# A change to a kernel

A Trainium2 kernel in Tile. Each change is traced through the code before it is run; then its result is given, and at the end why.

## The inputs

From the reference program:

~~~python
kernel_name = 'mk_decoder_preln_d1_seqx_r4_e0f460'
~~~

The reference program's inputs, by name, type and shape:

~~~text
x: float32 [16, 256, 512]
ctx_2048: float32 [16, 256, 512]
L0_attn_q_w: float32 [512, 512]
L0_attn_q_b: float32 [512]
L0_attn_k_w: float32 [512, 512]
L0_attn_k_b: float32 [512]
L0_attn_v_w: float32 [512, 512]
L0_attn_v_b: float32 [512]
L0_attn_o_w: float32 [512, 512]
L0_attn_o_b: float32 [512]
L0_xattn_ssm_kernel: float32 [32, 512]
L0_xattn_D: float32 [32]
L0_ffn_w_gate_up: float32 [2816, 512]
L0_ffn_w_down: float32 [512, 1408]
~~~

## The kernel

This version passes the check below. Lines that stand in the diff are not repeated here, as marked.

~~~python
from contextlib import ExitStack
import concourse.bass as bass
import concourse.tile as tile
from concourse import mybir
from concourse.masks import make_identity
from concourse._compat import with_exitstack
F32 = mybir.dt.float32
F32R = mybir.dt.float32r
BF16 = mybir.dt.bfloat16
F16 = mybir.dt.float16
I32 = mybir.dt.int32
AF = mybir.ActivationFunctionType
ALU = mybir.AluOpType
AX = mybir.AxisListType
PSUM = bass.MemoryType.PSUM
DRAM = bass.MemoryType.DRAM
LN_EPS = 1e-5
Q_EPS = 1e-8
QMAX = 127.0
RND = 12582912.0
NEG = -1.0e30
EXPMASK = 0x7F800000
def ap(base, off, dims):
    return bass.AP(base.tensor, base.offset + off, [list(base.ap[0])] + [list(d) for d in dims])
@with_exitstack
def kernel_body(
    ctx: ExitStack,
    tc: tile.TileContext,
    x, ctxt, q_w, q_b, k_w, k_b, v_w, v_b, o_w, o_b, ssm, dskip, w_gu, w_dn, out,
):
    nc = tc.nc
    NB, S, D = x.shape
    H = 16
    HD = D // H
    SCALE = float(HD) ** -0.5
    I = w_dn.shape[1]
    CH = ssm.shape[0]
    HB = 8
    NHF = NB // HB
    NCG = 4
    NKV = 288
    P = 128
    KC = D // P
    IC = I // P
    dram = ctx.enter_context(tc.tile_pool(name="dram", bufs=1, space=DRAM))
    cst = ctx.enter_context(tc.tile_pool(name="cst", bufs=1))
    def dtile(shape, dt, name):
        return dram.tile(shape, dt, tag=name, name=name)
    x1_d = dtile([NB, S, D], F32, "x1_d")
    kv_d = [[dtile([P, 4, 2, NKV], F16, f"kv_d{f}_{h}") for h in range(CH)] for f in range(NHF)]
    rs_d = dtile([NHF, NCG, P, 4], F32, "rs_d")
    pad_d = dtile([CH, 2, P, 640], F16, "pad_d")
    sg_d = dtile([CH, 1], F32, "sg_d")
    w1_d = dtile([KC, P, 2 * I], BF16, "w1_d")
    w2_d = dtile([IC, P, D], BF16, "w2_d")
    sw1_d = dtile([2 * I, 1], F32, "sw1_d")
    sw2_d = dtile([D, 1], F32, "sw2_d")
    idf = cst.tile([P, P], F32, name="idf")
    make_identity(nc, idf)
    idb = cst.tile([P, P], BF16, name="idb")
    nc.vector.tensor_copy(idb, idf)
    maskf = cst.tile([P, P], F32, name="maskf")
    nc.gpsimd.memset(maskf, 0.0)
    nc.gpsimd.affine_select(
        out=maskf, in_=maskf, compare_op=ALU.is_ge, fill=NEG, base=0,
        pattern=[[-1, P]], channel_multiplier=1,
    )
    maskb = cst.tile([P, P], BF16, name="maskb")
    nc.vector.tensor_copy(maskb, maskf)
    mhalf = cst.tile([P, 4], F32, name="mhalf")
    nc.gpsimd.memset(mhalf, -0.5)
    rnd = cst.tile([P, 1], F32, name="rnd")
    nc.gpsimd.memset(rnd, RND)
    def tokens(t, f, c, j):
        return bass.AP(t.tensor, t.offset + ((f * HB + j) * S + 64 * c) * D,
                       [[D, 64], [2 * S * D, 4], [1, D]])
    def layernorm_stats(pool, src, n, nm):
        st = pool.tile([P, n, 6], F32, tag="ln_st", name=f"st_{nm}")
        mv = pool.tile([P, n, 2], F32, tag="ln_mv", name=f"mv_{nm}")
        for i in range(n):
            nc.vector.bn_stats(st[:, i, :], src[:, i, :])
            nc.vector.bn_aggr(mv[:, i, :], st[:, i, :])
        r = pool.tile([P, n], F32, tag="ln_r", name=f"r_{nm}")
        nc.vector.tensor_scalar(r, mv[:, :, 1], LN_EPS, None, ALU.add)
        nc.gpsimd.tensor_tensor(r, r, mhalf[:, :n], ALU.pow)
        return mv, r
    with ExitStack() as ph:
        wp = ph.enter_context(tc.tile_pool(name="wp", bufs=1))
        ldp = ph.enter_context(tc.tile_pool(name="ldp", bufs=2))
        ap1 = ph.enter_context(tc.tile_pool(name="ap1", bufs=1))
# ... lines 91 to 101 stand in the diff
            nc.sync.dma_start(wl, w.rearrange("(o p) i -> p o i", p=P))
            hi = wp.tile([P, KC, D], F32R, name=f"w{nm}_hi")
            lo = wp.tile([P, KC, D], F32R, name=f"w{nm}_lo")
            for kc in range(KC):
                pt = pj(f"w{nm}{kc}")
                for oc in range(KC):
                    nc.tensor.transpose(pt[:, oc * P:(oc + 1) * P], wl[:, oc, kc * P:(kc + 1) * P], idf)
                if nm == "q":
                    nc.scalar.activation(hi[:, kc, :], pt, AF.Copy, scale=SCALE)
                    nc.vector.scalar_tensor_tensor(
                        lo[:, kc, :], pt, SCALE, hi[:, kc, :].bitcast(F32), ALU.mult, ALU.subtract)
                else:
                    nc.scalar.copy(hi[:, kc, :], pt)
                    nc.vector.tensor_tensor(lo[:, kc, :], pt, hi[:, kc, :].bitcast(F32), ALU.subtract)
            wT[nm] = (hi, lo)
        bq = wp.tile([P, KC], F32, name="bq")
        bk = wp.tile([P, KC], F32, name="bk")
        bv = wp.tile([P, KC], F32, name="bv")
        for t, src in ((bq, q_b), (bk, k_b), (bv, v_b)):
            nc.sync.dma_start(t, src.rearrange("(c p) -> p c", p=P))
        nc.vector.tensor_scalar(bq, bq, SCALE, None, ALU.mult)
        def mm3(ps, lh, ll, rh, rl, first, last):
            nc.tensor.matmul(ps, lh, rh, start=first, stop=False)
            nc.tensor.matmul(ps, lh, rl, start=False, stop=False)
            nc.tensor.matmul(ps, ll, rh, start=False, stop=last)
        brow = wp.tile([P, D], F32, name="brow")
        ob = ldp.tile([P, D], F32, tag="row", name="ob")
        nc.sync.dma_start(ob, bass.AP(o_b.tensor, o_b.offset, [[0, P], [1, D]]))
        pb = pj("brow")
        for kc in range(KC):
            vh = ldp.tile([P, P], F32R, tag="vh", name=f"vh{kc}")
            vl = ldp.tile([P, P], F32R, tag="vl", name=f"vl{kc}")
            vbc = bv[:, kc:kc + 1].to_broadcast([P, P])
            nc.vector.tensor_copy(vh, vbc)
# ... lines 136 to 142 stand in the diff
            xn = ap2.tile([P, 2, D], F32, tag="xn", bufs=1, name=f"xn{b}")
# ... lines 144 to 149 stand in the diff
                pt = pj(f"xT{b}_{c2}")
                for c in range(2):
                    for t in range(2):
                        nc.tensor.transpose(
                            pt[:, c * S + t * P: c * S + (t + 1) * P],
                            xn[:, t, (2 * c2 + c) * P:(2 * c2 + c + 1) * P], idf)
                p3 = pt.rearrange("p (c s) -> p c s", c=2)
# ... lines 157 to 260 stand in the diff
                    mm3(po, ah[:, kc, t * P:(t + 1) * P], al[:, kc, t * P:(t + 1) * P],
# ... lines 262 to 268 stand in the diff
                nc.sync.dma_start(ct[64 * j:64 * j + 64, :, :],
                                  tokens(ctxt, f, c, j))
            sm = kvp.tile([P, 4, 4], F32, tag="sm", bufs=2, name=f"sm{f}_{c}")
            nc.vector.tensor_reduce(sm[:, 0, :], ct, op=ALU.max, axis=AX.X, apply_absolute_value=True)
            nc.vector.tensor_scalar(sm[:, 0, :], sm[:, 0, :], 2.0 ** -100, None, ALU.max)
            si = sm.bitcast(I32)
            nc.vector.tensor_scalar(si[:, 1, :], si[:, 0, :], EXPMASK, None, ALU.bitwise_and)
            nc.vector.tensor_scalar(si[:, 2, :], si[:, 1, :], -1, (127 + 127 + 6) << 23, ALU.mult, ALU.add)
            nc.vector.tensor_scalar(si[:, 3, :], si[:, 1, :], 6 << 23, None, ALU.subtract)
            nc.sync.dma_start(rs_d[f, c], sm[:, 3, :])
# ... lines 279 to 293 stand in the diff
                nc.gpsimd.tensor_tensor(
                    ap(p, 0, [[NKV, 4], [64, 4], [1, 64]]),
                    ap(kT, o, [[96, 4], [0, 4], [1, 64]]),
                    ap(kT, o, [[96, 4], [8, 4], [1, 64]]), ALU.mult)
                nc.gpsimd.tensor_tensor(
                    p[:, :, 256:NKV],
                    ap(kT, o, [[96, 4], [1, 32]]),
                    ap(kT, o + 32, [[96, 4], [1, 32]]), ALU.mult)
                nc.scalar.copy(kv[:, :, 0, :], p)
                nc.gpsimd.tensor_tensor(kv[:, :, 1, :], p, kv[:, :, 0, :], ALU.subtract)
                nc.sync.dma_start(kv_d[f][8 * c + h], kv)
        kr = ldp.tile([CH, 512], F32, tag="row", name="kr")
        kd = ldp.tile([CH, 4], F32, tag="kd", bufs=1, name="kd")
        nc.sync.dma_start(kr, ssm)
        nc.sync.dma_start(kd[:, 0:1], dskip.rearrange("(h o) -> h o", o=1))
        nc.vector.tensor_tensor(kr[:, 0:1], kr[:, 0:1], kd[:, 0:1], ALU.add)
        nc.vector.tensor_reduce(kd[:, 0:1], kr, op=ALU.max, axis=AX.X, apply_absolute_value=True)
        nc.vector.tensor_scalar(kd[:, 0:1], kd[:, 0:1], 2.0 ** -100, None, ALU.max)
        kdi = kd.bitcast(I32)
        nc.vector.tensor_scalar(kdi[:, 1:2], kdi[:, 0:1], EXPMASK, None, ALU.bitwise_and)
        nc.vector.tensor_scalar(kdi[:, 2:3], kdi[:, 1:2], -1, (127 + 127 + 14) << 23, ALU.mult, ALU.add)
        nc.vector.tensor_scalar(kdi[:, 3:4], kdi[:, 1:2], 14 << 23, None, ALU.subtract)
        nc.sync.dma_start(sg_d, kd[:, 3:4])
        nc.vector.tensor_scalar(kr, kr, kd[:, 2:3], None, ALU.mult)
        pad = ldp.tile([CH, 2, 640], F16, tag="row", name="pad")
        nc.vector.memset(pad, 0.0)
        nc.vector.tensor_copy(pad[:, 0, 127:639], kr)
        nc.vector.tensor_tensor(pad[:, 1, 127:639], kr, pad[:, 0, 127:639], ALU.subtract)
        for j in range(2):
            nc.sync.dma_start(pad_d[:, j, :, :], ap(pad, j * 640, [[0, P], [1, 640]]))
        def quantise_rows(src, width, s_dst, nm):
            w = ldp.tile([P, width], F32, tag="wl", bufs=1, name=f"qw_{nm}")
            nc.sync.dma_start(w, src)
            s = ldp.tile([P, 2], F32, tag="qs", name=f"qs_{nm}")
            nc.vector.tensor_reduce(s[:, 0:1], w, op=ALU.max, axis=AX.X, apply_absolute_value=True)
            nc.vector.tensor_scalar(s[:, 0:1], s[:, 0:1], 1.0 / QMAX, Q_EPS, ALU.mult, ALU.max)
            nc.vector.reciprocal(s[:, 1:2], s[:, 0:1])
            nc.sync.dma_start(s_dst, s[:, 0:1])
            nc.scalar.activation(w, w, AF.Identity, bias=rnd, scale=s[:, 1:2])
# ... lines 333 to 339 stand in the diff
            nc.vector.tensor_scalar(q, pt.rearrange("p (c o) -> p c o", c=KC), RND, None, ALU.subtract)
            nc.sync.dma_start(w1_d[:, :, rt * P:(rt + 1) * P].rearrange("c p o -> p c o"), q)
        def weights_dn(rt):
# ... lines 343 to 349 stand in the diff
                nc.vector.tensor_scalar(
# ... lines 351 to 371 stand in the diff
        ff = ph.enter_context(tc.tile_pool(name="ff", bufs=2))
        ps_c = ph.enter_context(tc.tile_pool(name="ps_c", bufs=2, space=PSUM))
        ps_t = ph.enter_context(tc.tile_pool(name="ps_t", bufs=2, space=PSUM))
        ps_f = ph.enter_context(tc.tile_pool(name="ps_f", bufs=3, space=PSUM))
        ps_d = ph.enter_context(tc.tile_pool(name="ps_d", bufs=1, space=PSUM))
        def tr(nm):
            return ps_t.tile([P, 512], F32, tag="tr", name=f"tr_{nm}")
        w1 = fw.tile([P, KC, 2 * I], BF16, name="w1")
        nc.sync.dma_start(w1, w1_d.rearrange("c p o -> p c o"))
        w2 = fw.tile([P, IC, D], BF16, name="w2")
        nc.sync.dma_start(w2, w2_d.rearrange("c p o -> p c o"))
        sw1 = fw.tile([P, 2 * I], F32, name="sw1")
        nc.sync.dma_start(sw1, bass.AP(sw1_d.tensor, sw1_d.offset, [[0, P], [1, 2 * I]]))
        sw2 = fw.tile([P, D], F32, name="sw2")
        nc.sync.dma_start(sw2, bass.AP(sw2_d.tensor, sw2_d.offset, [[0, P], [1, D]]))
        sgt = fw.tile([P, NCG], F32, name="sgt")
        for c in range(NCG):
            for j in range(2):
                nc.sync.dma_start(
                    sgt[64 * j:64 * j + 64, c:c + 1],
                    bass.AP(sg_d.tensor, sg_d.offset + 8 * c, [[1, 8], [0, 8], [1, 1]]))
        UW = 5 * 64 + 3 * 88
        us = []
        for j in range(2):
            u = fw.tile([P, 4, UW], F32, name=f"u{j}")
# ... lines 397 to 403 stand in the diff
            rs = cv.tile([P, 4], F32, tag="rs", name=f"rs{f}_{c}")
            nc.sync.dma_start(rs, rs_d[f, c])
            mv, r = layernorm_stats(cv, x1, 4, f"b{f}_{c}")
            nc.gpsimd.tensor_tensor(r, r, rs, ALU.mult)
            nc.vector.tensor_scalar(r, r, sgt[:, c:c + 1], None, ALU.mult)
            qT = cv.tile([P, 8, 4, 12, HB], F32, tag="qT", bufs=1, name=f"qT{f}_{c}")
            qs = []
            for bp in range(4):
                q = cv.tile([P, D], F32, tag="q", bufs=4, name=f"bq{f}_{c}_{bp}")
                nc.vector.tensor_scalar(q, x1[:, bp, :], mv[:, bp, 0:1], r[:, bp:bp + 1],
                                        ALU.subtract, ALU.mult)
                qs.append(q)
            for li in range(4):
                pt = tr(f"q{f}_{c}_{li}")
                for bp in range(4):
                    nc.tensor.transpose(pt[:, bp * P:(bp + 1) * P], qs[bp][:, li * P:(li + 1) * P], idf)
                nc.scalar.copy(ap(qT, li * 96, [[1, HB], [384, 8], [8, 8]]),
# ... lines 421 to 428 stand in the diff
                T = cv.tile([P, 2, 512], F16, tag="T", bufs=2, name=f"T{f}_{hh}")
                nc.sync.dma_start(T, bass.AP(pad_d.tensor, pad_d.offset + hh * 2 * P * 640 + 127,
                                             [[639, P], [P * 640, 2], [1, 512]]))
                u = us[h % 2]
                for li in range(4):
                    pc = ps_c.tile([P, 512], F32, tag="c", name=f"c{f}_{hh}_{li}")
                    reg = pc[:, :NKV]
                    for mi in range(li + 1):
                        d = (li - mi) * P
                        nc.tensor.matmul(reg, T[:, 0, d:d + P], kv[:, mi, 0, :], start=mi == 0, stop=False)
                        nc.tensor.matmul(reg, T[:, 0, d:d + P], kv[:, mi, 1, :], start=False, stop=False)
                        nc.tensor.matmul(reg, T[:, 1, d:d + P], kv[:, mi, 0, :], start=False, stop=mi == li)
                    qo = h * 384 + li * 96
                    uo = li * UW
                    nc.vector.tensor_tensor(
                        ap(u, uo, [[64, 4], [1, 64]]), ap(pc, 0, [[64, 4], [1, 64]]),
                        ap(qT, qo, [[8, 4], [1, 64]]), ALU.mult)
                    nc.vector.tensor_tensor(
                        ap(u, uo + 256, [[32, 2], [1, 32]]), ap(pc, 256, [[0, 2], [1, 32]]),
                        ap(qT, qo + 32, [[32, 2], [1, 32]]), ALU.mult)
                    nc.vector.tensor_tensor(
                        ap(u, uo + 320 + 8, [[96, 3], [1, 64]]), ap(pc, 64, [[64, 3], [1, 64]]),
                        ap(qT, qo, [[0, 3], [1, 64]]), ALU.mult)
                o = ap(oT, 8 * h, [[512, 4], [1, 8], [64, 8]])
                g = nc.gpsimd
                g.tensor_tensor(vs, ap(u, 320, [[UW, 4], [1, 88]]), ap(u, 408, [[UW, 4], [1, 88]]), ALU.add)
                g.tensor_tensor(vs, vs, ap(u, 496, [[UW, 4], [1, 88]]), ALU.add)
                g.tensor_tensor(vs[:, :, 0:24], vs[:, :, 0:24], vs[:, :, 64:88], ALU.add)
                a = ap(u, 0, [[UW, 4], [1, 128]])
                g.tensor_tensor(a, a, ap(u, 128, [[UW, 4], [1, 128]]), ALU.add)
                a = ap(u, 0, [[UW, 4], [1, 64]])
                g.tensor_tensor(a, a, ap(u, 64, [[UW, 4], [1, 64]]), ALU.add)
# ... lines 461 to 476 stand in the diff
            nc.vector.tensor_scalar(xn, xt, mv[:, 0, 0:1], r, ALU.subtract, ALU.mult)
            s = ff.tile([P, 8], F32, tag="s", name=f"s{nm}")
            nc.vector.tensor_reduce(s[:, 0:1], xn, op=ALU.max, axis=AX.X, apply_absolute_value=True)
            nc.vector.tensor_scalar(s[:, 0:1], s[:, 0:1], 1.0 / QMAX, Q_EPS, ALU.mult, ALU.max)
            nc.vector.reciprocal(s[:, 1:2], s[:, 0:1])
            nc.scalar.activation(xn, xn, AF.Identity, bias=rnd, scale=s[:, 1:2])
            pt = tr(f"x{nm}")
            for kc in range(KC):
# ... lines 485 to 492 stand in the diff
                    nc.tensor.matmul(pg[:, :NW], xq[:, kc, :], w1[:, kc, n * NW:(n + 1) * NW],
                                     start=kc == 0, stop=kc == KC - 1)
                nc.vector.tensor_tensor(g1[:, n * NW:(n + 1) * NW], pg[:, :NW],
# ... lines 496 to 501 stand in the diff
                for kc in range(KC):
                    nc.tensor.matmul(pg[:, :NW], xq[:, kc, :], w1[:, kc, I + n * NW:I + (n + 1) * NW],
                                     start=kc == 0, stop=kc == KC - 1)
                nc.vector.tensor_tensor(hp[:, n * NW:(n + 1) * NW], pg[:, :NW],
                                        g1[:, n * NW:(n + 1) * NW], ALU.mult)
            nc.vector.tensor_reduce(s[:, 2:3], hp, op=ALU.max, axis=AX.X, apply_absolute_value=True)
            nc.vector.tensor_scalar(s[:, 2:3], s[:, 2:3], s[:, 0:1], 1.0 / QMAX, ALU.mult, ALU.mult)
            nc.vector.tensor_scalar(s[:, 2:3], s[:, 2:3], Q_EPS, None, ALU.max)
# ... lines 510 to 523 stand in the diff
            o1 = ff.tile([P, D], F32, tag="o1", name=f"o1{nm}")
            nc.vector.scalar_tensor_tensor(o1, pd, s[:, 2:3], sw2, ALU.mult, ALU.mult)
# ... lines 526 to 536 stand in the diff
    "L0_ffn_w_gate_up", "L0_ffn_w_down",
]
_OUTS = [((16, 256, 512), "float32")]
def kernel(**inputs):
    import numpy as _np
    import concourse.bacc as _bacc
    import concourse.tile as _tile
    from concourse import mybir as _mybir
    from concourse.bass_utils import run_bass_kernel_spmd as _run
    nc = _bacc.Bacc("TRN2", target_bir_lowering=False, num_devices=1)
    arrays, args = {}, []
    for name in _INS:
        a = _np.ascontiguousarray(inputs[name])
        arrays[f"in_{name}_dram"] = a
        args.append(nc.dram_tensor(f"in_{name}_dram", a.shape, _mybir.dt.from_np(a.dtype), kind="ExternalInput").ap())
    for i, (shape, dtype) in enumerate(_OUTS):
        dt = _mybir.dt.from_np(_np.dtype(dtype))
        args.append(nc.dram_tensor(f"out_{i}_dram", shape, dt, kind="ExternalOutput").ap())
    with _tile.TileContext(nc) as tc:
        kernel_body(tc, *args)
    r = _run(nc, [arrays], core_ids=[0])
    got = tuple(r.results[0][f"out_{i}_dram"] for i in range(len(_OUTS)))
    return got[0]
~~~

## The check

Each version is built for the chip and then run in the instruction-level simulator with its race detector on. The run must end, and the outputs must be finite and agree with the reference within bounds. A version can fail by a data race, a semaphore race, a deadlock, NaN or inf, wrong values, a read of memory that it has not written, or a refusal by the build. The simulator fills memory that was never written with NaN and refuses most reads of bytes that still belong to an earlier tile. Tile gives a tile its slot at its first write; tiles of one tag take their slots in the order in which the code first writes them, while other ready work may be reordered; a deadlock over slots is found when the kernel is built.

## Change 1, to the kernel above

~~~diff
--- before.py
+++ after.py
@@ -91,11 +91,14 @@
         ap2 = ph.enter_context(tc.tile_pool(name="ap2", bufs=2))
         kvp = ph.enter_context(tc.tile_pool(name="kvp", bufs=1))
         ps_pj = ph.enter_context(tc.tile_pool(name="ps_pj", bufs=2, space=PSUM))
-        ps_s = ph.enter_context(tc.tile_pool(name="ps_s", bufs=3, space=PSUM))
+        ps_sd = ph.enter_context(tc.tile_pool(name="ps_sd", bufs=1, space=PSUM))
+        ps_s = ph.enter_context(tc.tile_pool(name="ps_s", bufs=2, space=PSUM))
         ps_pt = ph.enter_context(tc.tile_pool(name="ps_pt", bufs=2, space=PSUM))
         ps_av = ph.enter_context(tc.tile_pool(name="ps_av", bufs=1, space=PSUM))
         def pj(nm):
             return ps_pj.tile([P, 512], F32, tag="pj", name=f"pj_{nm}")
+        def sd(nm):
+            return ps_sd.tile([P, 512], F32, tag="sd", name=f"sd_{nm}")
         wT = {}
         for nm, w in (("v", v_w), ("q", q_w), ("k", k_w), ("o", o_w)):
             wl = ldp.tile([P, KC, D], F32, tag="wl", bufs=1, name=f"wl_{nm}")
@@ -136,7 +139,9 @@
             nc.vector.tensor_tensor(vl, vbc, vh.bitcast(F32), ALU.subtract)
             mm3(pb, vh, vl, wT["o"][0][:, kc, :], wT["o"][1][:, kc, :], kc == 0, kc == KC - 1)
         nc.vector.tensor_tensor(brow, pb, ob, ALU.add)
-        def attention(b):
+        xts, xhl, vts, lins, ahl = {}, {}, {}, {}, {}
+        stks, prs = {}, {}
+        def norm(b):
             xt = ap2.tile([P, 2, D], F32, tag="xt", name=f"xt{b}")
             nc.sync.dma_start(xt, x[b].rearrange("(t p) d -> p t d", p=P))
             mv, r = layernorm_stats(ap2, xt, 2, f"a{b}")
@@ -144,6 +149,10 @@
             for t in range(2):
                 nc.vector.tensor_scalar(
                     xn[:, t, :], xt[:, t, :], mv[:, t, 0:1], r[:, t:t + 1], ALU.subtract, ALU.mult)
+            nc.gpsimd.tensor_tensor(xt, xt, ap(brow, 0, [[0, 2], [1, D]]), ALU.add)
+            xts[b] = (xt, xn)
+        def turn(b):
+            xn = xts[b][1]
             xh = ap2.tile([P, KC, S], F32R, tag="xh", bufs=1, name=f"xh{b}")
             xl = ap2.tile([P, KC, S], F32R, tag="xl", bufs=1, name=f"xl{b}")
             for c2 in range(KC // 2):
@@ -157,104 +166,119 @@
                 sl = slice(2 * c2, 2 * c2 + 2)
                 nc.scalar.copy(xh[:, sl, :], p3)
                 nc.vector.tensor_tensor(xl[:, sl, :], p3, xh[:, sl, :].bitcast(F32), ALU.subtract)
-            nc.gpsimd.tensor_tensor(xt, xt, ap(brow, 0, [[0, 2], [1, D]]), ALU.add)
-            v = ap2.tile([P, 2, D], F32, tag="v", bufs=1, name=f"v{b}")
-            for t in range(2):
-                pv = pj(f"v{b}_{t}")
+            xhl[b] = (xh, xl)
+        def values(b, t):
+            xh, xl = xhl[b]
+            if t == 0:
+                vts[b] = ap2.tile([P, 2, D], F32, tag="v", name=f"v{b}")
+            pv = pj(f"v{b}_{t}")
+            for kc in range(KC):
+                mm3(pv, xh[:, kc, t * P:(t + 1) * P], xl[:, kc, t * P:(t + 1) * P],
+                    wT["v"][0][:, kc, :], wT["v"][1][:, kc, :], kc == 0, kc == KC - 1)
+            nc.scalar.copy(vts[b][:, t, :], pv)
+        def project(b, g):
+            xh, xl = xhl[b]
+            gs = slice(g * P, (g + 1) * P)
+            pq = pj(f"qk{b}_{g}")
+            qkhl = ap2.tile([P, 4, S], F32R, tag="qkhl", name=f"qkhl{b}_{g}")
+            for j, nm in enumerate(("q", "k")):
                 for kc in range(KC):
-                    mm3(pv, xh[:, kc, t * P:(t + 1) * P], xl[:, kc, t * P:(t + 1) * P],
-                        wT["v"][0][:, kc, :], wT["v"][1][:, kc, :], kc == 0, kc == KC - 1)
-                nc.scalar.copy(v[:, t, :], pv)
-            linv = ap2.tile([P, 2, H], F32, tag="linv", name=f"linv{b}")
-            ah = ap1.tile([P, KC, S], F32R, tag="ah", name=f"ah{b}")
-            al = ap1.tile([P, KC, S], F32R, tag="al", name=f"al{b}")
-            for g in range(KC):
-                gs = slice(g * P, (g + 1) * P)
-                pq = pj(f"qk{b}_{g}")
-                qkhl = ap2.tile([P, 4, S], F32R, tag="qkhl", name=f"qkhl{b}_{g}")
-                for j, (nm, bias) in enumerate((("q", bq), ("k", bk))):
-                    reg = pq[:, j * S:(j + 1) * S]
-                    for kc in range(KC):
-                        mm3(reg, wT[nm][0][:, kc, gs], wT[nm][1][:, kc, gs],
-                            xh[:, kc, :], xl[:, kc, :], kc == 0, kc == KC - 1)
-                for j, (nm, bias) in enumerate((("q", bq), ("k", bk))):
-                    reg = pq[:, j * S:(j + 1) * S]
-                    th, tl = qkhl[:, 1 + j, :], qkhl[:, 3 * j, :]
-                    nc.scalar.activation(th, reg, AF.Identity, bias=bias[:, g:g + 1])
-                    nc.vector.scalar_tensor_tensor(
-                        tl, reg, bias[:, g:g + 1], th.bitcast(F32), ALU.add, ALU.subtract)
-                qk_d = dram.tile([4, P, S], F32, tag="qk_d", bufs=4, name=f"qk_d{b}_{g}")
-                nc.sync.dma_start(qk_d.rearrange("n p s -> p n s"), qkhl.bitcast(F32))
-                stk = ap2.tile([96, 2, 4, S], F32R, tag="st", name=f"st{b}_{g}")
-                def stack(r3, first, n, src):
-                    nc.sync.dma_start(
-                        stk[32 * r3:32 * r3 + 32].rearrange("r j h s -> r (j h) s")[:, 4 * first:4 * first + 4 * n, :].bitcast(F32),
-                        bass.AP(qk_d.tensor, qk_d.offset + src * P * S, [[S, 32], [32 * S, 4 * n], [1, S]]))
-                stack(0, 0, 2, 1)
-                stack(1, 0, 1, 1)
-                stack(1, 1, 1, 3)
-                stack(2, 0, 1, 0)
-                stack(2, 1, 1, 2)
-                nmax = ap2.tile([P, 2, 4], F32, tag="nmax", name=f"nmax{b}_{g}")
-                lsum = ap2.tile([P, 2, 4], F32, tag="lsum", name=f"lsum{b}_{g}")
-                p0 = ap2.tile([P, 4, P], F32, tag="p0", name=f"p0{b}_{g}")
-                p1 = ap2.tile([P, 4, S], F32, tag="p1", name=f"p1{b}_{g}")
-                for qc in range(2):
-                    nk = P * (qc + 1)
-                    pr = p0 if qc == 0 else p1
-                    for h2 in range(2):
-                        ps = ps_s.tile([P, 2, S], F32, tag="s", name=f"s{b}_{g}_{qc}_{h2}")
-                        for hh in range(2):
-                            h = 2 * h2 + hh
-                            nc.tensor.matmul(
-                                ps[:, hh, :], stk[:, 0, h, qc * P:(qc + 1) * P], stk[:, 1, h, :],
-                                start=True, stop=False)
-                            nc.tensor.matmul(
-                                ps[:, hh, qc * P:(qc + 1) * P], idb, maskb, start=False, stop=True)
-                        nc.vector.tensor_reduce(
-                            nmax[:, qc, 2 * h2:2 * h2 + 2], ps[:, :, :nk], op=ALU.max, axis=AX.X, negate=True)
-                        for hh in range(2):
-                            h = 2 * h2 + hh
-                            nc.scalar.activation(
-                                pr[:, h, :], ps[:, hh, :nk], AF.Exp,
-                                bias=nmax[:, qc, h:h + 1], accum_out=lsum[:, qc, h:h + 1])
-                nc.vector.reciprocal(linv[:, :, 4 * g:4 * g + 4], lsum)
-                t0 = ap2.tile([P, 4, S], F32, tag="t0", name=f"t0{b}_{g}")
-                t1 = ap2.tile([P, 4, P], F32, tag="t1", name=f"t1{b}_{g}")
+                    mm3(pq[:, j * S:(j + 1) * S], wT[nm][0][:, kc, gs], wT[nm][1][:, kc, gs],
+                        xh[:, kc, :], xl[:, kc, :], kc == 0, kc == KC - 1)
+            for j, bias in enumerate((bq, bk)):
+                reg = pq[:, j * S:(j + 1) * S]
+                th, tl = qkhl[:, 1 + j, :], qkhl[:, 3 * j, :]
+                nc.scalar.activation(th, reg, AF.Identity, bias=bias[:, g:g + 1])
+                nc.vector.scalar_tensor_tensor(
+                    tl, reg, bias[:, g:g + 1], th.bitcast(F32), ALU.add, ALU.subtract)
+            qk_d = dram.tile([4, P, S], F32, tag="qk_d", bufs=4, name=f"qk_d{b}_{g}")
+            nc.sync.dma_start(qk_d.rearrange("n p s -> p n s"), qkhl.bitcast(F32))
+            stk = ap2.tile([96, 2, 4, S], F32R, tag="st", name=f"st{b}_{g}")
+            def stack(r3, first, n, src):
+                nc.sync.dma_start(
+                    stk[32 * r3:32 * r3 + 32].rearrange("r j h s -> r (j h) s")[:, 4 * first:4 * first + 4 * n, :].bitcast(F32),
+                    bass.AP(qk_d.tensor, qk_d.offset + src * P * S, [[S, 32], [32 * S, 4 * n], [1, S]]))
+            stack(0, 0, 2, 1)
+            stack(1, 0, 1, 1)
+            stack(1, 1, 1, 3)
+            stack(2, 0, 1, 0)
+            stack(2, 1, 1, 2)
+            stks[b, g] = stk
+        def scores(b, g):
+            stk = stks.pop((b, g))
+            if g == 0:
+                lins[b] = ap2.tile([P, 2, H], F32, tag="linv", name=f"linv{b}")
+            nmax = ap2.tile([P, 2, 4], F32, tag="nmax", name=f"nmax{b}_{g}")
+            lsum = ap2.tile([P, 2, 4], F32, tag="lsum", name=f"lsum{b}_{g}")
+            p0 = ap2.tile([P, 4, P], F32, tag="p0", name=f"p0{b}_{g}")
+            p1 = ap2.tile([P, 4, S], F32, tag="p1", name=f"p1{b}_{g}")
+            for qc in range(2):
+                nk = P * (qc + 1)
+                pr = p0 if qc == 0 else p1
                 for h2 in range(2):
-                    pt = ps_pt.tile([P, 2, S], F32, tag="pt", name=f"pt{b}_{g}_{h2}")
+                    ps = ps_s.tile([P, 2, S], F32, tag="s", name=f"s{b}_{g}_{qc}_{h2}")
                     for hh in range(2):
                         h = 2 * h2 + hh
-                        nc.tensor.transpose(pt[:, hh, 0:P], p0[:, h, :], idf)
-                        nc.tensor.transpose(pt[:, hh, P:S], p1[:, h, 0:P], idf)
-                    if h2 == 0:
-                        nc.scalar.copy(t0[:, 2 * h2:2 * h2 + 2, :], pt)
-                    else:
-                        nc.vector.tensor_copy(t0[:, 2 * h2:2 * h2 + 2, :], pt)
-                pt = ps_pt.tile([P, 4, P], F32, tag="pt", name=f"pt{b}_{g}_2")
-                for h in range(4):
-                    nc.tensor.transpose(pt[:, h, :], p1[:, h, P:S], idf)
-                nc.vector.tensor_copy(t1, pt)
-                pa = ps_av.tile([P, 2, S], F32, tag="av", name=f"av{b}_{g}")
-                lb = ap2.tile([P, 2, P], F32, tag="lb", bufs=1, name=f"lb{b}_{g}")
-                nc.gpsimd.tensor_copy(ap(lb, 0, [[P, 2], [32, 4], [1, 32]]),
-                                      ap(linv, 4 * g, [[H, 2], [1, 4], [0, 32]]))
-                for qc in range(2):
-                    nc.tensor.transpose(pa[:, 1, qc * P:(qc + 1) * P], lb[:, qc, :], idf)
-                for h in range(4):
-                    c0 = g * P + h * HD
-                    nc.tensor.matmul(pa[32 * h:32 * h + 32, 0, :], v[:, 0, c0:c0 + HD], t0[:, h, :],
-                                     start=True, stop=False, tile_position=(0, 32 * h))
-                for h in range(4):
-                    c0 = g * P + h * HD
-                    nc.tensor.matmul(pa[32 * h:32 * h + 32, 0, P:S], v[:, 1, c0:c0 + HD], t1[:, h, :],
-                                     start=False, stop=True, tile_position=(0, 32 * h))
-                lt = ap2.tile([P, S], F32, tag="lt", bufs=1, name=f"lt{b}_{g}")
-                nc.scalar.copy(lt, pa[:, 1, :])
-                at = ap2.tile([P, S], F32, tag="at", bufs=1, name=f"at{b}_{g}")
-                nc.vector.tensor_tensor(at, pa[:, 0, :], lt, ALU.mult)
-                nc.scalar.copy(ah[:, g, :], at)
-                nc.gpsimd.tensor_tensor(al[:, g, :], at, ah[:, g, :].bitcast(F32), ALU.subtract)
+                        nc.tensor.matmul(
+                            ps[:, hh, :], stk[:, 0, h, qc * P:(qc + 1) * P], stk[:, 1, h, :],
+                            start=True, stop=False)
+                        nc.tensor.matmul(
+                            ps[:, hh, qc * P:(qc + 1) * P], idb, maskb, start=False, stop=True)
+                    nc.vector.tensor_reduce(
+                        nmax[:, qc, 2 * h2:2 * h2 + 2], ps[:, :, :nk], op=ALU.max, axis=AX.X, negate=True)
+                    for hh in range(2):
+                        h = 2 * h2 + hh
+                        nc.scalar.activation(
+                            pr[:, h, :], ps[:, hh, :nk], AF.Exp,
+                            bias=nmax[:, qc, h:h + 1], accum_out=lsum[:, qc, h:h + 1])
+            nc.vector.reciprocal(lins[b][:, :, 4 * g:4 * g + 4], lsum)
+            prs[b, g] = (p0, p1)
+        def weigh(b, g):
+            p0, p1 = prs.pop((b, g))
+            v, linv = vts[b], lins[b]
+            if g == 0:
+                ahl[b] = (ap1.tile([P, KC, S], F32R, tag="ah", name=f"ah{b}"),
+                          ap1.tile([P, KC, S], F32R, tag="al", name=f"al{b}"))
+            ah, al = ahl[b]
+            lb = ap2.tile([P, 2, P], F32, tag="lb", bufs=1, name=f"lb{b}_{g}")
+            nc.gpsimd.tensor_scalar(ap(lb, 0, [[P, 2], [32, 4], [1, 32]]),
+                                    ap(linv, 4 * g, [[H, 2], [1, 4], [0, 32]]), 1.0, None, ALU.mult)
+            t0 = ap2.tile([P, 4, S], F32, tag="t0", name=f"t0{b}_{g}")
+            t1 = ap2.tile([P, 4, P], F32, tag="t1", name=f"t1{b}_{g}")
+            for h2 in range(2):
+                pt = ps_pt.tile([P, 2, S], F32, tag="pt", name=f"pt{b}_{g}_{h2}")
+                for hh in range(2):
+                    h = 2 * h2 + hh
+                    nc.tensor.transpose(pt[:, hh, 0:P], p0[:, h, :], idf)
+                    nc.tensor.transpose(pt[:, hh, P:S], p1[:, h, 0:P], idf)
+                if h2 == 0:
+                    nc.scalar.copy(t0[:, 2 * h2:2 * h2 + 2, :], pt)
+                else:
+                    nc.vector.tensor_copy(t0[:, 2 * h2:2 * h2 + 2, :], pt)
+            pt = ps_pt.tile([P, 4, P], F32, tag="pt", name=f"pt{b}_{g}_2")
+            for h in range(4):
+                nc.tensor.transpose(pt[:, h, :], p1[:, h, P:S], idf)
+            nc.vector.tensor_copy(t1, pt)
+            pa = ps_av.tile([P, 2, S], F32, tag="av", name=f"av{b}_{g}")
+            for qc in range(2):
+                nc.tensor.transpose(pa[:, 1, qc * P:(qc + 1) * P], lb[:, qc, :], idf)
+            for h in range(4):
+                c0 = g * P + h * HD
+                nc.tensor.matmul(pa[32 * h:32 * h + 32, 0, :], v[:, 0, c0:c0 + HD], t0[:, h, :],
+                                 start=True, stop=False, tile_position=(0, 32 * h))
+            for h in range(4):
+                c0 = g * P + h * HD
+                nc.tensor.matmul(pa[32 * h:32 * h + 32, 0, P:S], v[:, 1, c0:c0 + HD], t1[:, h, :],
+                                 start=False, stop=True, tile_position=(0, 32 * h))
+            lt = ap2.tile([P, S], F32, tag="lt", bufs=1, name=f"lt{b}_{g}")
+            nc.scalar.copy(lt, pa[:, 1, :])
+            at = ap2.tile([P, S], F32, tag="at", bufs=1, name=f"at{b}_{g}")
+            nc.vector.tensor_tensor(at, pa[:, 0, :], lt, ALU.mult)
+            nc.scalar.copy(ah[:, g, :], at)
+            nc.gpsimd.tensor_tensor(al[:, g, :], at, ah[:, g, :].bitcast(F32), ALU.subtract)
+        def project_out(b):
+            ah, al = ahl.pop(b)
+            xt = xts[b][0]
             for t in range(2):
                 po = pj(f"o{b}_{t}")
                 for kc in range(KC):
@@ -262,7 +286,8 @@
                         wT["o"][0][:, kc, :], wT["o"][1][:, kc, :], kc == 0, kc == KC - 1)
                 nc.vector.tensor_tensor(xt[:, t, :], po, xt[:, t, :], ALU.add)
             nc.sync.dma_start(x1_d[b].rearrange("(t p) d -> p t d", p=P), xt)
-        def pairs(f, c):
+        kTs = {}
+        def pairs_load(f, c):
             kT = kvp.tile([P, 8, 4, 12, HB], F32, tag="kT", name=f"kT{f}_{c}")
             ct = kvp.tile([P, 4, D], F32, tag="ct", name=f"ct{f}_{c}")
             for j in range(2):
@@ -279,15 +304,17 @@
             for bp in range(4):
                 nc.gpsimd.tensor_scalar(ct[:, bp, :], ct[:, bp, :], sm[:, 2, bp:bp + 1], None, ALU.mult)
             for li in range(4):
-                pt = pj(f"k{f}_{c}_{li}")
+                pt = sd(f"k{f}_{c}_{li}")
                 for bp in range(4):
                     nc.tensor.transpose(pt[:, bp * P:(bp + 1) * P], ct[:, bp, li * P:(li + 1) * P], idf)
                 src = pt.rearrange("p (b h i) -> p b h i", b=HB, h=8)
                 dst = ap(kT, li * 96, [[1, HB], [384, 8], [8, 8]])
                 nc.scalar.copy(dst, src)
-                nc.gpsimd.tensor_copy(ap(kT, li * 96 + 64, [[384, 8], [1, 32]]),
-                                      ap(kT, li * 96, [[384, 8], [1, 32]]))
-            for h in range(8):
+                nc.gpsimd.tensor_scalar(ap(kT, li * 96 + 64, [[384, 8], [1, 32]]),
+                                        ap(kT, li * 96, [[384, 8], [1, 32]]), 1.0, None, ALU.mult)
+            kTs[f, c] = kT
+        def pairs(f, c, h):
+                kT = kTs[f, c]
                 p = kvp.tile([P, 4, NKV], F32, tag="p", bufs=1, name=f"p{f}_{c}_{h}")
                 kv = kvp.tile([P, 4, 2, NKV], F16, tag="kv", bufs=2, name=f"kv{f}_{c}_{h}")
                 o = h * 384
@@ -333,7 +360,7 @@
             return w
         def weights_gu(rt):
             w = quantise_rows(w_gu[rt * P:(rt + 1) * P, :], D, sw1_d[rt * P:(rt + 1) * P, :], f"g{rt}")
-            pt = pj(f"g{rt}")
+            pt = sd(f"g{rt}")
             for kc in range(KC):
                 nc.tensor.transpose(pt[:, kc * P:(kc + 1) * P], w[:, kc * P:(kc + 1) * P], idf)
             q = ldp.tile([P, KC, P], BF16, tag="qb", name=f"qb_g{rt}")
@@ -343,7 +370,7 @@
             w = quantise_rows(w_dn[rt * P:(rt + 1) * P, :], I, sw2_d[rt * P:(rt + 1) * P, :], f"d{rt}")
             for i0 in range(0, IC, 4):
                 n = min(4, IC - i0)
-                pt = pj(f"d{rt}_{i0}")
+                pt = sd(f"d{rt}_{i0}")
                 for j in range(n):
                     nc.tensor.transpose(pt[:, j * P:(j + 1) * P], w[:, (i0 + j) * P:(i0 + j + 1) * P], idf)
                 q = ldp.tile([P, KC, P], BF16, tag="qb", name=f"qb_d{rt}_{i0}")
@@ -351,21 +378,39 @@
                     q[:, :n, :], pt.rearrange("p (c o) -> p c o", c=KC)[:, :n, :], RND, None, ALU.subtract)
                 nc.sync.dma_start(
                     w2_d[i0:i0 + n, :, rt * P:(rt + 1) * P].rearrange("c p o -> p c o"), q[:, :n, :])
-        side = []
-        for i in range(max(NHF * NCG, 8)):
-            if i < NHF * NCG:
-                side.append((pairs, (i // NCG, i % NCG)))
-            for rt in range(3 * i, min(3 * i + 3, 2 * I // P)):
-                side.append((weights_gu, (rt,)))
-            if i < D // P:
-                side.append((weights_dn, (i,)))
-        done = 0
-        for b in range(NB):
-            attention(b)
-            upto = len(side) * (b + 1) // NB
-            for fn, a in side[done:upto]:
-                fn(*a)
-            done = upto
+        units = [(b, g) for b in range(NB) for g in range(KC)]
+        NU = len(units)
+        heads = [(f, c, h) for f in range(NHF) for c in range(NCG) for h in range(8)]
+        wjobs = [(weights_gu, rt) for rt in range(2 * I // P)] + [(weights_dn, rt) for rt in range(D // P)]
+        def share(jobs, i, n):
+            return jobs[len(jobs) * i // n:len(jobs) * (i + 1) // n]
+        norm(0)
+        turn(0)
+        values(0, 0)
+        values(0, 1)
+        project(0, 0)
+        project(0, 1)
+        scores(0, 0)
+        for u, (b, g) in enumerate(units):
+            if g == 1 and b + 1 < NB:
+                norm(b + 1)
+            if u + 1 < NU:
+                scores(*units[u + 1])
+            if g == 2 and b + 1 < NB:
+                turn(b + 1)
+            if u + 2 < NU:
+                project(*units[u + 2])
+            if g >= 2 and b + 1 < NB:
+                values(b + 1, g - 2)
+            weigh(b, g)
+            if g == KC - 1:
+                project_out(b)
+            for f, c, h in share(heads, u, NU):
+                if h == 0:
+                    pairs_load(f, c)
+                pairs(f, c, h)
+            for fn, rt in share(wjobs, u, NU):
+                fn(rt)
     with ExitStack() as ph:
         fw = ph.enter_context(tc.tile_pool(name="fw", bufs=1))
         cv = ph.enter_context(tc.tile_pool(name="cv", bufs=2))
@@ -397,7 +442,9 @@
             nc.vector.memset(u, 0.0)
             us.append(u)
         vs = fw.tile([P, 4, 88], F32, name="vsum")
-        def conv(f, c):
+        x1s, qTs, oTs, rss = {}, {}, {}, {}
+        fst = {}
+        def conv_load(f, c):
             x1 = cv.tile([P, 4, D], F32, tag="x1", bufs=2, name=f"bx1_{f}_{c}")
             for j in range(2):
                 nc.sync.dma_start(x1[64 * j:64 * j + 64, :, :], tokens(x1_d, f, c, j))
@@ -421,8 +468,11 @@
                                pt.rearrange("p (b h i) -> p b h i", b=HB, h=8))
                 nc.scalar.copy(ap(qT, li * 96 + 64, [[384, 8], [1, 32]]),
                                ap(qT, li * 96, [[384, 8], [1, 32]]))
-            oT = cv.tile([P, 4, 4, P], F32, tag="oT", bufs=1, name=f"oT{f}_{c}")
-            for h in range(8):
+            x1s[f, c], qTs[f, c], rss[f, c] = x1, qT, rs
+        def conv(f, c, h):
+                if h == 0:
+                    oTs[f, c] = cv.tile([P, 4, 4, P], F32, tag="oT", bufs=1, name=f"oT{f}_{c}")
+                oT, qT = oTs[f, c], qTs[f, c]
                 hh = 8 * c + h
                 kv = cv.tile([P, 4, 2, NKV], F16, tag="kv", bufs=2, name=f"bkv{f}_{hh}")
                 nc.sync.dma_start(kv, kv_d[f][hh])
@@ -461,16 +511,18 @@
                 g.tensor_tensor(a, a, ap(u, 256, [[UW, 4], [1, 64]]), ALU.add)
                 g.tensor_tensor(o, ap(u, 0, [[UW, 4], [8, 8], [1, 8]]),
                                 ap(vs, 0, [[88, 4], [8, 8], [1, 8]]), ALU.add)
-            for bp in range(4):
+        def conv_out(f, c, bp):
+                x1, rs, oT = x1s[f, c], rss[f, c], oTs[f, c]
                 pt = tr(f"o{f}_{c}_{bp}")
                 for li in range(4):
                     nc.tensor.transpose(
                         pt[:, li * P:(li + 1) * P], oT[:, li, bp, :], idf)
                 nc.vector.scalar_tensor_tensor(
                     x1[:, bp, :], pt, rs[:, bp:bp + 1], x1[:, bp, :], ALU.mult, ALU.add)
-            return x1
-        def ffn(f, c, bp, x2):
+        NW = I // 4
+        def ffn_x(f, c, bp):
             nm = f"{f}_{c}_{bp}"
+            x2 = x1s[f, c]
             xt = x2[:, bp, :]
             mv, r = layernorm_stats(ff, x2[:, bp:bp + 1, :], 1, f"f{nm}")
             xn = ff.tile([P, D], F32, tag="xn", name=f"xn{nm}")
@@ -485,8 +537,11 @@
                 nc.tensor.transpose(pt[:, kc * P:(kc + 1) * P], xn[:, kc * P:(kc + 1) * P], idf)
             xq = ff.tile([P, KC, P], BF16, tag="xq", name=f"xq{nm}")
             nc.vector.tensor_scalar(xq, pt.rearrange("p (c t) -> p c t", c=KC), RND, None, ALU.subtract)
+            fst[f, c, bp] = dict(nm=nm, xt=xt, s=s, xq=xq)
+        def ffn_g(f, c, bp):
+            st = fst[f, c, bp]
+            nm, s, xq = st["nm"], st["s"], st["xq"]
             g1 = ff.tile([P, I], F32, tag="g1", name=f"g1{nm}")
-            NW = I // 4
             for n in range(4):
                 pg = ps_f.tile([P, 512], F32, tag="f", name=f"g{nm}_{n}")
                 for kc in range(KC):
@@ -496,6 +551,10 @@
                                         sw1[:, n * NW:(n + 1) * NW], ALU.mult)
             nc.scalar.activation(g1, g1, AF.Silu, scale=s[:, 0:1])
             nc.gpsimd.tensor_tensor(g1, g1, sw1[:, I:], ALU.mult)
+            st["g1"] = g1
+        def ffn_u(f, c, bp):
+            st = fst[f, c, bp]
+            nm, s, xq, g1 = st["nm"], st["s"], st["xq"], st["g1"]
             hp = ff.tile([P, I], F32, tag="hp", name=f"hp{nm}")
             for n in range(4):
                 pg = ps_f.tile([P, 512], F32, tag="f", name=f"u{nm}_{n}")
@@ -510,14 +569,22 @@
             nc.vector.reciprocal(s[:, 3:4], s[:, 2:3])
             nc.vector.tensor_scalar(s[:, 3:4], s[:, 3:4], s[:, 0:1], None, ALU.mult)
             nc.scalar.activation(hp, hp, AF.Identity, bias=rnd, scale=s[:, 3:4])
+            st["hp"] = hp
+        def ffn_h(f, c, bp):
+            st = fst[f, c, bp]
+            nm, hp = st["nm"], st["hp"]
             hq = ff.tile([P, IC, P], BF16, tag="hq", name=f"hq{nm}")
             for i0 in range(0, IC, 4):
                 n = min(4, IC - i0)
                 pt = tr(f"h{nm}_{i0}")
                 for j in range(n):
                     nc.tensor.transpose(pt[:, j * P:(j + 1) * P], hp[:, (i0 + j) * P:(i0 + j + 1) * P], idf)
-                nc.vector.tensor_scalar(
-                    hq[:, i0:i0 + n, :], pt.rearrange("p (c t) -> p c t", c=4)[:, :n, :], RND, None, ALU.subtract)
+                nc.scalar.activation(
+                    hq[:, i0:i0 + n, :], pt.rearrange("p (c t) -> p c t", c=4)[:, :n, :], AF.Copy, bias=-RND)
+            st["hq"] = hq
+        def ffn_d(f, c, bp):
+            st = fst.pop((f, c, bp))
+            nm, hq, s, xt = st["nm"], st["hq"], st["s"], st["xt"]
             pd = ps_d.tile([P, 512], F32, tag="d", name=f"d{nm}")
             for ic in range(IC):
                 nc.tensor.matmul(pd, hq[:, ic, :], w2[:, ic, :], start=ic == 0, stop=ic == IC - 1)
@@ -526,11 +593,32 @@
             nc.gpsimd.tensor_tensor(o1, o1, xt, ALU.add)
             for j in range(2):
                 nc.sync.dma_start(out[f * HB + 2 * bp + j, 64 * c:64 * c + 64, :], o1[64 * j:64 * j + 64, :])
-        for f in range(NHF):
-            for c in range(NCG):
-                x2 = conv(f, c)
+        groups = [(f, c) for f in range(NHF) for c in range(NCG)]
+        tiles = [(f, c, bp) for f, c in groups for bp in range(4)]
+        NT = len(tiles)
+        def at(fn, i):
+            if 0 <= i < NT:
+                fn(*tiles[i])
+        conv_load(*groups[0])
+        for step in range(8 * (len(groups) + 1) + 4):
+            gi, h = divmod(step, 8)
+            k = step // 2 - 4
+            if gi < len(groups):
+                conv(*groups[gi], h)
+            if step % 2 == 0:
+                at(ffn_g, k)
+                at(ffn_h, k - 1)
+            else:
+                at(ffn_u, k)
+                at(ffn_d, k - 1)
+                if h != 7:
+                    at(ffn_x, k + 1)
+            if h == 7 and gi < len(groups):
                 for bp in range(4):
-                    ffn(f, c, bp, x2)
+                    conv_out(*groups[gi], bp)
+                at(ffn_x, k + 1)
+            if h == 5 and gi + 1 < len(groups):
+                conv_load(*groups[gi + 1])
 _INS = [
     "x", "ctx_2048", "L0_attn_q_w", "L0_attn_q_b", "L0_attn_k_w", "L0_attn_k_b", "L0_attn_v_w",
     "L0_attn_v_b", "L0_attn_o_w", "L0_attn_o_b", "L0_xattn_ssm_kernel", "L0_xattn_D",
~~~

### Trace

1. The hunks in order:
 - PSUM pools: `ps_s` goes from 3 to 2 buffers, and a new `ps_sd` has 1, used by `sd()`.
 - `attention` is split into `norm`, `turn`, `values`, `project`, `scores`, `weigh` and `project_out`. Tag `v` goes from 1 buffer to 2, and the `brow` add moves earlier.
 - `lb` and the kT duplicate become `gpsimd.tensor_scalar` times 1.0.
 - `pairs` is split into `pairs_load` and a per-head `pairs`. The transposes of `weights_gu`, `weights_dn` and `pairs_load` move from `pj` to `sd`.
 - The side list becomes a schedule of units.
 - `conv` is split into `conv_load`, `conv` and `conv_out`. `ffn` is split into x, g, u, h and d.
 - `hq` is evacuated by an `activation` Copy with bias -RND.
 - The last loop becomes a pipeline over `step`.

2. PSUM. Phase 1 has pj 2 + sd 1 + s 2 + pt 2 + av 1 = 8 banks, each tile 2 KiB. Phase 2 keeps c 2 + tr 2 + f 3 + d 1 = 8. Both fit.

3. Does the second `v` buffer overflow SBUF in phase 1? Per partition, small tiles rounded to 32 B:
 - cst: 512+256+512+256+32+32 = 1600.
 - wp: 8*8192+96+2048 = 67680.
 - ldp: wl 8192 (NW ≤ 512 implies I ≤ 2048), row 5120, vh and vl 2048, kd 32, qs 64, qb 2048, together 17504.
 - ap1: 8192.
 - ap2: xt 8192, xn+xh+xl 12288, v 8192, linv 256, qkhl 8192, st 16384, nmax+lsum 128, p0 4096, p1 8192, t0 8192, t1 4096, lb+lt+at 3072, LayerNorm tiles 256, together 81536.
 - kvp: 12288+8192+4608+9216+128 = 34432.
 The sum is 210944, against 208 KiB = 212992. It fits with 2048 bytes left, on the Trainium skill's approximate usable size (SBUF page).

4. Phase 1 order, first trips. The prologue runs norm(0), turn(0), both values, project(0,0), project(0,1) and scores(0,0).
 - u=0: scores(0,1), project(0,2), weigh(0,0).
 - u=1: norm(1), scores(0,2), project(0,3), weigh(0,1).
 - u=2: scores(0,3), turn(1), project(1,0), values(1,0), weigh(0,2).
 - u=3: scores(1,0), project(1,1), values(1,1), weigh(0,3), project_out(0).
 `xh` has one buffer. Its last reader for b=0 is project(0,3) at u=1, and turn(1) writes at u=2. `xn(1)` is written at u=1, after turn(0). `v(2)` comes at u=6, after weigh(0,3). `st`, `p0` and `p1` have at most two live. `ah(1)` is written at u=4, after project_out(0). At the last unit the guards skip scores, project and norm. Every slot is released by code placed earlier.

5. The moved add, `nc.gpsimd.tensor_tensor(xt, xt, ap(brow...))`, follows both `tensor_scalar` reads of `xt`, and project_out adds onto the result later. Its order comes from Tile's dependencies, and `brow` was written before the loop.

6. Side work: NHF*NCG*8 = 64 heads over 64 units is one each, so `h == 0` calls `pairs_load` every eighth unit. The single kT slot is freed by `pairs(…, 7)` one unit earlier. `share` covers all weight jobs. The times-1.0 copies keep the same patterns in SBUF, and the kT source (0..31) and destination (64..95) are disjoint.

7. In `weigh` the PE order into `pa` is as before: transposes, then the `start=True` matmul per quadrant, then columns P:S accumulate where its bits are set. `hq` through ScalarE reads PSUM and writes bf16 to SBUF, which is legal. Subtracting RND is exact for the small integers.

8. Phase 2, step 5 (gi=0, h=5): `conv_load(*groups[1])` precedes conv heads 6 and 7 of group 0. `qT` has `bufs=1`, so can its first `scalar.copy` ever get the slot? It waits for heads 6 and 7 to read qT(0). Two `tr` tiles of the load sit filled meanwhile. Heads 6 and 7 use ps_c, T, kv and u, and no `tr`. At these steps k = -2 and -1, so `ffn_g` and `ffn_h` do nothing. Ready work may be scheduled past the blocked copy, so this load alone forces no cycle. `x1(1)` takes the second x1 slot.

9. Step 13 (gi=1, h=5, k=6-4=2): the code calls ffn_u(2), ffn_d(1), ffn_x(3), then `conv_load(*groups[2])`. Its first write is the DMA into `x1`, tag `x1`, `bufs=2`. The slots hold x1(0) and x1(1), so x1(2) needs x1(0) released. Who still reads x1(0)? Tiles 0..3 belong to group 0, and `fst` stores `xt = x2[:, bp, :]`. `ffn_d` reads it in `nc.gpsimd.tensor_tensor(o1, o1, xt, ALU.add)`. ffn_d(2) is called at step 15 (k=3) and ffn_d(3) at step 17 (k=4). Both come after the load.

10. Could reordering rescue this, as in step 8? ffn_d(2) needs `hq` from ffn_h(2), called at step 14. That makes `pt = tr(f"h{nm}_{i0}")`, tag `tr`. The load at step 13 already makes four `tr` tiles, `tr(f"q{f}_{c}_{li}")`, and tiles of one tag are first written in code order. So ffn_h(2)'s transposes cannot start before the load's transposes. Those read `qs`, computed by `tensor_scalar` from x1(2), which has no slot.

11. The chain closes: x1(2) waits for x1(0)'s release, which waits for ffn_d(2), which waits for ffn_h(2)'s `tr`. That waits for the load's `tr` tiles, which wait for x1(2). No reordering inside the stated rules breaks it, since every edge is a data or slot edge. ffn_d(3) adds the same cycle through ffn_h(3) at step 16.

12. Other phase 2 places. `rs(2)` needs rs(0), last read by conv_out(0) at step 7, so it is free. `oT(1)` is created at step 8 after conv_out(0) at step 7. ffn_x(0) runs at step 7 after conv_out, so x1 is complete. g1 and hp have two buffers and one or two live. The final step is 8*9+3 = 75, where k-1 = 32 is out of range. ffn_d(31) ran at step 73, so the tail is complete.

13. Ranking: the only fault found is the slot cycle at step 13, certain on every schedule and met at build time, before any value is simulated. The tight SBUF sum is a lesser risk that appears to fit. The forecast is a deadlock over the `x1` and `tr` slots.

Verdict before the run: it deadlocks (chance of passing: 4 in 100).

### Result

The version deadlocked.

~~~text
DeadlockException: Deadlock detected!
Tile bx1_0_2_11721 (needed by I-11722, InstDMACopy from kernel.py::450) is waiting for a slot of tag 'x1' of pool 'cv' (bufs=2); all of that tag's slots are held by bx1_0_0_10455, bx1_0_1_10855.
Tile rs0_3_12718 (needed by I-12719, InstDMACopy from kernel.py::452) is waiting for a slot of tag 'rs' of pool 'cv' (bufs=2); all of that tag's slots are held by rs0_1_10858, rs0_2_11724.
Tile bkv0_18_12259 (needed by I-12260, InstDMACopy from kernel.py::478) is waiting for a slot of tag 'kv' of pool 'cv' (bufs=2); all of that tag's slots are held by bkv0_16_12031, bkv0_17_12133.
Tile T0_18_12261 (needed by I-12262, InstDMACopy from kernel.py::480) is waiting for a slot of tag 'T' of pool 'cv' (bufs=2); all of that tag's slots are held by T0_16_12033, T0_17_12135.
Tile c0_16_2_12052 (needed by I-12053, InstMatmult from kernel.py::488) is waiting for a slot of tag 'c' of pool 'ps_c' (bufs=2); all of that tag's slots are held by c0_16_0_12035, c0_16_1_12042.
If the tiles on a line above must be live at the same time, raise bufs= for their tag or give some of them another tag.
  line 643, in kernel: with _tile.TileContext(nc) as tc:
~~~

## Why change 1 failed

Another version passed the same check. Against the failing version:

~~~diff
--- before.py
+++ after.py
@@ -445,7 +445,7 @@
         x1s, qTs, oTs, rss = {}, {}, {}, {}
         fst = {}
         def conv_load(f, c):
-            x1 = cv.tile([P, 4, D], F32, tag="x1", bufs=2, name=f"bx1_{f}_{c}")
+            x1 = cv.tile([P, 4, D], F32, tag="x1", bufs=3, name=f"bx1_{f}_{c}")
             for j in range(2):
                 nc.sync.dma_start(x1[64 * j:64 * j + 64, :, :], tokens(x1_d, f, c, j))
             rs = cv.tile([P, 4], F32, tag="rs", name=f"rs{f}_{c}")
@@ -453,7 +453,7 @@
             mv, r = layernorm_stats(cv, x1, 4, f"b{f}_{c}")
             nc.gpsimd.tensor_tensor(r, r, rs, ALU.mult)
             nc.vector.tensor_scalar(r, r, sgt[:, c:c + 1], None, ALU.mult)
-            qT = cv.tile([P, 8, 4, 12, HB], F32, tag="qT", bufs=1, name=f"qT{f}_{c}")
+            qT = cv.tile([P, 8, 4, 12, HB], F32, tag="qT", bufs=2, name=f"qT{f}_{c}")
             qs = []
             for bp in range(4):
                 q = cv.tile([P, D], F32, tag="q", bufs=4, name=f"bq{f}_{c}_{bp}")
@@ -471,7 +471,7 @@
             x1s[f, c], qTs[f, c], rss[f, c] = x1, qT, rs
         def conv(f, c, h):
                 if h == 0:
-                    oTs[f, c] = cv.tile([P, 4, 4, P], F32, tag="oT", bufs=1, name=f"oT{f}_{c}")
+                    oTs[f, c] = cv.tile([P, 4, 4, P], F32, tag="oT", bufs=2, name=f"oT{f}_{c}")
                 oT, qT = oTs[f, c], qTs[f, c]
                 hh = 8 * c + h
                 kv = cv.tile([P, 4, 2, NKV], F16, tag="kv", bufs=2, name=f"bkv{f}_{hh}")
~~~

The decider is slot order in tag `x1`, which has `bufs=2`. Step 13 of the last loop calls `conv_load(*groups[2])`, whose first write is the DMA into `bx1_0_2`. The message says both slots are held by `bx1_0_0` and `bx1_0_1`.

The first is still needed: `fst` keeps `xt = x2[:, bp, :]`, and `ffn_d` reads it in `nc.gpsimd.tensor_tensor(o1, o1, xt, ALU.add)`. For group 0, tile 2 is read at step 15 and tile 3 at step 17. `ffn_d(2)` needs `ffn_h(2)` from step 14, whose `tr` tiles must be first written after the load's four `tr(f"q{f}_{c}_{li}")`. Those transposes read `qs`, computed from the x1 tile that has no slot. The message does not name `tr`, so this closing edge is likely.

The `rs`, `kv`, `T` and `c` lines are followers. `rs0_1` waits for `conv_out`, and the products that would free `c0_16_0` read a `qT` never filled.

The version that passed raises three tags: `x1` to 3, and `qT` and `oT` to 2. Of these only `x1` is named in the message, and `bufs=3` on it removes the reported wait: `bx1_0_2` takes a third slot, and the load at step 21 reuses group 0's, whose last read was coded at step 17. No run shown raises `x1` alone, so that it would suffice by itself is inferred from the code. The rule of first writes in code order per tag is the stated rule of the check.

On a chip. The build stops while the instructions are being ordered, so no program exists and nothing reaches a chip.

The trace in hindsight. Steps 9 to 11 decided it: x1(2) waits for x1(0), held by `ffn_d(2)` and `ffn_d(3)`, behind the load's `tr` tiles. The message confirms the waiting tile and both holders; the `tr` edge stays likely.

Step 8 is false in "At these steps k = -2 and -1": heads 6 and 7 run at steps 6 and 7, and `step // 2 - 4` is -1 at both; -2 belongs to step 5. `ffn_g` and `ffn_h` still do nothing there.

Step 3's total recounts to 210944 bytes, about 1,900 under the limit, and the build raised no space error. Step 12's claim that rs(2) gets a slot is confirmed: `rs0_2` holds one.

To carry over. When a loop is software-pipelined in Tile, count for each tag how many tiles are live at the point of the next first write, including views kept in a dictionary for a late stage, and check whether the late reader waits behind the new load in another shared tag.
